# A change to a kernel

A Trainium2 kernel in raw Bass. Each change is traced through the code before it is run; then its result is given, and at the end why.

## The inputs

From the reference program:

~~~python
kernel_name = 'mk_conv_preact_d1_conv_nchw384_624409'
_drawn_inputs = setup_inputs
def setup_inputs(seed: int = 0):
    np.random.seed(seed)
    _w = jnp.asarray
    def _rec_inputs():
        import jax
        import jax.numpy as jnp
        _gk = jax.random.key(seed)
        x = -0.0001476 + 0.9999 * jax.random.normal(jax.random.fold_in(_gk, 1), (32, 384, 56, 56), jnp.float32)
        return x
    x = _rec_inputs()
    def _L0_conv_setup():
        import jax, jax.numpy as jnp
        import numpy as np
        B, C, H, W = (32, 384, 56, 56)
        key = jax.random.key(seed)
        k1, k2, k3 = jax.random.split(key, 3)
        x = jax.random.normal(k1, (B, C, H, W), dtype=jnp.float32)
        weight = jax.random.normal(k2, (C, 1, H, 1), dtype=jnp.float32) * 0.02
        bias = jax.random.normal(k3, (C,), dtype=jnp.float32)
        return {'x': x, 'weight': weight, 'bias': bias}
    _L0_conv_all = _L0_conv_setup()
    _L0_conv_in = {k: v for k, v in _L0_conv_all.items() if k in ('weight', 'bias', )}
    del _L0_conv_all
    return {
        "x": x,
        "L0_conv_weight": _L0_conv_in["weight"],
        "L0_conv_bias": _L0_conv_in["bias"],
    }
def setup_inputs(seed=0):
    import zlib
    import numpy as np
    out = dict(_drawn_inputs(seed))
    spreads = {}
    factors = {}
    for name, (base, spread) in spreads.items():
        noise = np.random.default_rng([zlib.crc32(name.encode()), seed]).standard_normal(out[name].shape)
        drawn = base * np.exp(spread * noise) if base else spread * noise
        out[name] = jnp.asarray(drawn.astype(out[name].dtype))
    for name, factor in factors.items():
        out[name] = (out[name] * factor).astype(out[name].dtype)
    return out
~~~

## The kernel

This version passes the check below.

~~~python
import itertools
from contextlib import ExitStack
import concourse.bass as bass
from concourse import mybir
ALU = mybir.AluOpType
ACT = mybir.ActivationFunctionType
AXIS = mybir.AxisListType
F32 = mybir.dt.float32
B, C, H, W = 32, 384, 56, 56
GROUPS = 32
CG = C // GROUPS
EPS = 1e-5
PAR = 2
P = 128
SIDE = P // PAR
QUARTER = SIDE // 2
LANES = ((4, 5, 6, 3), (0, 1, 2, 3))
SHARED = 3
SPARE_ROWS = ((3, QUARTER), (P - QUARTER + 3, P))
DATA = PAR * H
PIECES = ((0, P, 2, 0), (1, P, 4, 64), (35, 99, 4, 96))
WIDE = (3, P, 4)
WIDE_ROWS = 32
WIDE_SLOTS = (0, 1)
BP = 8
HALVES = 2
CH = CG // HALVES
ROW = CH * W
FREE = BP * ROW
N = BP * W
UNITS = GROUPS * B // (PAR * BP)
PER_GROUP = UNITS // GROUPS
COUNT = CG * H * W
SUBS = HALVES * BP * 2
BLOCK = SIDE * CG
TAPS = PAR * BLOCK
XS = 6
NS = 2
RS = 4
BANKS = 6
KEEP = 4
LEAD_STATS = 3
LEAD_COEF = 2
LEAD_NORM = 1
DVE_CH = (0, 2, 4, 6, 8, 10)
ACT_CH = (1, 3, 5, 7, 9, 11)
def row_of(i):
    q, g, j = i // QUARTER, i % QUARTER // 4, i % 4
    return 8 * LANES[q][j] + g
def is_data(p):
    return not (p % 4 == 3 and any(a <= p < b for a, b in SPARE_ROWS))
def through(channels, u, c):
    return u * len(channels) + sum(k <= c for k in channels)
def build(nc, x, wide, taps, bias, out):
    with ExitStack() as ctx:
        def sb(name, shape):
            return ctx.enter_context(nc.sbuf_tensor(name, shape, F32))
        def psum(name, shape):
            return ctx.enter_context(nc.psum_tensor(name, shape, F32))
        def sem(name):
            return ctx.enter_context(nc.semaphore(name))
        xt = sb("xt", [P, XS, HALVES, FREE])
        xn = sb("xn", [P, NS, HALVES, FREE])
        kept = sb("kept", [P, KEEP, N])
        runs = sb("runs", [P, 2, TAPS])
        bias_all = sb("bias_all", [P, C])
        neg_mean = sb("neg_mean", [P, P])
        avg = sb("avg", [P, P])
        avg_dev = sb("avg_dev", [P, P])
        eps = sb("eps", [P, 1])
        warm = sb("warm", [P, 1])
        three_halves = sb("three_halves", [P, BP])
        st = sb("st", [P, RS, HALVES, BP, 6])
        mpart = sb("mpart", [P, BP, 2])
        msum = sb("msum", [P, RS, BP])
        nmean = sb("nmean", [P, RS, BP])
        dev = sb("dev", [P, RS, SUBS])
        var = sb("var", [P, RS, BP])
        std = sb("std", [P, RS, BP])
        r0 = sb("r0", [P, RS, BP])
        hv = sb("hv", [P, BP])
        newt = sb("newt", [P, BP])
        rstd = sb("rstd", [P, RS, BP])
        shift = sb("shift", [P, RS, BP])
        conv = [psum(f"conv{p}", [P, 512]) for p in range(BANKS)]
        p_mean = psum("p_mean", [P, 512])
        p_var = psum("p_var", [P, 512])
        slot_zeroed = [sem(f"slot_zeroed{s}") for s in range(XS)]
        x_loaded = [[sem(f"x_loaded{s}_{h}") for h in range(HALVES)] for s in range(XS)]
        out_stored = [[sem(f"out_stored{s}_{h}") for h in range(HALVES)] for s in range(XS)]
        taps_loaded = [sem(f"taps_loaded{s}") for s in range(2)]
        bias_loaded = sem("bias_loaded")
        consts_set = sem("consts_set")
        runs_zeroed = sem("runs_zeroed")
        taps_laid = sem("taps_laid")
        pool_link = sem("pool_link")
        stats_ready = sem("stats_ready")
        msum_ready = sem("msum_ready")
        mean_ready = sem("mean_ready")
        nmean_ready = sem("nmean_ready")
        dev_ready = sem("dev_ready")
        pvar_ready = sem("pvar_ready")
        var_ready = sem("var_ready")
        std_ready = sem("std_ready")
        r0_ready = sem("r0_ready")
        coef_ready = sem("coef_ready")
        norm_ready = sem("norm_ready")
        conv_ready = sem("conv_ready")
        dve_taken = sem("dve_taken")
        act_evicted = sem("act_evicted")
        pool_added = sem("pool_added")
        def channel_of(tile, slot, c):
            half = tile[0:P, slot, c // CH, :].rearrange("k (b c w) -> k b c w", b=BP, c=CH)
            return half[:, :, c % CH, :]
        def bias_of(u, c):
            k = u // PER_GROUP * CG + c
            return bias_all[:, k:k + 1]
        def kept_of(u, c):
            return kept[:, (through(ACT_CH, u, c) - 1) % KEEP, :].rearrange("k (b w) -> k b w", b=BP)
        def bank(c):
            return conv[c % BANKS][:, 0:N]
        def bank_bw(c):
            return bank(c).rearrange("k (b w) -> k b w", b=BP)
        block = ctx.enter_context(nc.Block())
        @block.sync
        def _(sp):
            def load(n, h):
                if n >= UNITS:
                    return
                slot = n % XS
                if n >= XS:
                    sp.wait_ge(out_stored[slot][h], 16 * len(PIECES) * (n // XS))
                for a, b, step, row in PIECES[:2]:
                    sp.dma_start(xt[a:b:step, slot, h, :], x[n, row:row + len(range(a, b, step)), h, :]
                                 ).then_inc(x_loaded[slot][h], 16)
                if n in WIDE_SLOTS:
                    a, b, step = WIDE
                    sp.dma_start(xt[a:b:step, slot, h, :], wide[n, :, h, :]).then_inc(x_loaded[slot][h], 16)
                else:
                    a, b, step, row = PIECES[2]
                    sp.dma_start(xt[a:b:step, slot, h, :], x[n, row:DATA, h, :]).then_inc(x_loaded[slot][h], 16)
            def load_taps(g):
                sp.dma_start(runs[0:SIDE, g % 2, 0:BLOCK], taps[g]).then_inc(taps_loaded[g % 2], 16)
            def store(u, h):
                last = (h + 1) * CH - 1
                sp.wait_ge(dve_taken, through(DVE_CH, u, last))
                sp.wait_ge(pool_added, through(ACT_CH, u, last))
                for a, b, step, row in PIECES:
                    sp.dma_start(out[u, row:row + len(range(a, b, step)), h, :], xt[a:b:step, u % XS, h, :]
                                 ).then_inc(out_stored[u % XS][h], 16)
            for h in range(HALVES):
                load(0, h)
            for h in range(HALVES):
                load(1, h)
            sp.wait_ge(runs_zeroed, 1)
            load_taps(0)
            sp.dma_start(bias_all[:], bias).then_inc(bias_loaded, 16)
            for n in range(2, XS):
                sp.wait_ge(slot_zeroed[n], 1)
                for h in range(HALVES):
                    load(n, h)
                if n == 3:
                    load_taps(1)
            for u in range(UNITS):
                for h in range(HALVES):
                    store(u, h)
                    g = u // PER_GROUP + 2
                    if h == 1 and u % PER_GROUP == PER_GROUP - 1 and g < GROUPS:
                        load_taps(g)
                    if u >= 1:
                        load(u - 1 + XS, h)
            for s in range(XS):
                for h in range(HALVES):
                    sp.wait_ge(out_stored[s][h], 16 * len(PIECES) * len(range(s, UNITS, XS)))
        @block.gpsimd
        def _(pool):
            link = itertools.count(1)
            def chained(ins):
                ins.then_inc(pool_link, 1)
                pool.wait_ge(pool_link, next(link))
            part = 1.0 / (H * SUBS // BP)
            for m, value in ((neg_mean, -part), (avg, 1.0 / COUNT), (avg_dev, part)):
                chained(nc.gpsimd.memset(m[:], 0.0))
                for par in range(PAR):
                    side = slice(par * SIDE, (par + 1) * SIDE)
                    chained(nc.gpsimd.memset(m[side, side], value))
                for a, b in SPARE_ROWS:
                    chained(nc.gpsimd.memset(m[:, a:b:4], 0.0))
            nc.gpsimd.memset(three_halves[:], 1.5).then_inc(consts_set, 1)
            pool.wait_ge(consts_set, 2)
            nc.gpsimd.memset(xt[:, 4, :, :], 0.0).then_inc(slot_zeroed[4], 1)
            def add_means(n):
                r = n % RS
                pool.wait_ge(stats_ready, n + 1)
                chained(nc.gpsimd.tensor_tensor(
                    mpart[:], st[:, r, 0, :, :].rearrange("k b (e f) -> k b e f", e=2)[:, :, :, 1],
                    st[:, r, 1, :, :].rearrange("k b (e f) -> k b e f", e=2)[:, :, :, 1], ALU.add))
                nc.gpsimd.tensor_tensor(msum[:, r, :], mpart[:, :, 0], mpart[:, :, 1], ALU.add
                                        ).then_inc(msum_ready, 1)
            def deviations(n):
                r = n % RS
                pool.wait_ge(nmean_ready, n + 1)
                d = dev[:, r, :].rearrange("k (h b e) -> k h b e", h=HALVES, b=BP)
                for h in range(HALVES):
                    means = st[:, r, h, :, :].rearrange("k b (e f) -> k b e f", e=2)[:, :, :, 1]
                    nm = nmean[:, r, :].rearrange("k (b o) -> k b o", o=1).broadcast_to([P, BP, 2])
                    ins = nc.gpsimd.tensor_tensor(d[:, h], means, nm, ALU.add)
                    ins.then_inc(pool_link, 1)
                    top = next(link)
                pool.wait_ge(pool_link, top)
                nc.gpsimd.tensor_tensor(dev[:, r, :], dev[:, r, :], dev[:, r, :], ALU.mult).then_inc(dev_ready, 1)
            def newton(n):
                r = n % RS
                pool.wait_ge(var_ready, n + 1)
                chained(nc.gpsimd.tensor_scalar(hv[:], var[:, r, :], EPS, -0.5, ALU.add, ALU.mult))
                pool.wait_ge(r0_ready, n + 1)
                chained(nc.gpsimd.tensor_tensor(newt[:], r0[:, r, :], r0[:, r, :], ALU.mult))
                chained(nc.gpsimd.tensor_tensor(newt[:], newt[:], hv[:], ALU.mult))
                chained(nc.gpsimd.tensor_tensor(newt[:], newt[:], three_halves[:], ALU.add))
                chained(nc.gpsimd.tensor_tensor(rstd[:, r, :], newt[:], r0[:, r, :], ALU.mult))
                nc.gpsimd.tensor_tensor(shift[:, r, :], nmean[:, r, :], rstd[:, r, :], ALU.mult
                                        ).then_inc(coef_ready, 1)
            def add_x(u, c):
                pool.wait_ge(act_evicted, through(ACT_CH, u, c))
                cell = channel_of(xt, u % XS, c)
                nc.gpsimd.tensor_tensor(cell, cell, kept_of(u, c), ALU.add).then_inc(pool_added, 1)
            for n in range(LEAD_COEF):
                add_means(n)
                deviations(n)
                newton(n)
            add_means(LEAD_COEF)
            nc.gpsimd.memset(xt[:, 5, :, :], 0.0).then_inc(slot_zeroed[5], 1)
            for u in range(UNITS):
                n = u + LEAD_COEF
                add_x(u, ACT_CH[0])
                if n < UNITS:
                    deviations(n)
                for c in ACT_CH[1:4]:
                    add_x(u, c)
                if n < UNITS:
                    newton(n)
                add_x(u, ACT_CH[4])
                if n + 1 < UNITS:
                    add_means(n + 1)
                add_x(u, ACT_CH[5])
        @block.vector
        def _(dve):
            nc.vector.memset(eps[:], EPS).then_inc(consts_set, 1)
            nc.vector.memset(runs[:], 0.0).then_inc(runs_zeroed, 1)
            def stats(n, k0, k1):
                for k in range(k0, k1):
                    h, b = k // BP, k % BP
                    if b == 0:
                        dve.wait_ge(x_loaded[n % XS][h], 16 * len(PIECES) * (n // XS + 1))
                    ins = nc.vector.bn_stats(st[:, n % RS, h, b, :], xt[0:P, n % XS, h, b * ROW:(b + 1) * ROW])
                if k1 == HALVES * BP:
                    ins.then_inc(stats_ready, 1)
            def lay_out(g):
                dve.wait_ge(taps_loaded[g % 2], 16 * (g // 2 + 1))
                src = runs[0:SIDE, g % 2, 0:BLOCK].rearrange("k (t j c) -> k t j c", j=4, c=CG)
                dst = runs[SIDE:P, g % 2, BLOCK:TAPS].rearrange("k (t j c) -> k t j c", j=4, c=CG)
                nc.vector.tensor_copy(dst[:, :, 0:SHARED, :], src[:, :, 0:SHARED, :])
                nc.vector.tensor_copy(dst[:, 0:8, SHARED, :], src[:, 8:16, SHARED, :]).then_inc(taps_laid, 1)
            def add_vars(n):
                dve.wait_ge(pvar_ready, n + 1)
                parts = p_var[:, n % RS * SUBS:(n % RS + 1) * SUBS]
                nc.vector.tensor_reduce(var[:, n % RS, :], parts.rearrange("k (h b e) -> k b h e", h=HALVES, b=BP),
                                        AXIS.XY, ALU.add).then_inc(var_ready, 1)
            def invert(n):
                dve.wait_ge(std_ready, n + 1)
                nc.vector.reciprocal(r0[:, n % RS, :], std[:, n % RS, :]).then_inc(r0_ready, 1)
            def take(u, c):
                dve.wait_ge(conv_ready, u * CG + c + 1)
                cell = channel_of(xt, u % XS, c)
                nc.vector.scalar_tensor_tensor(out=cell, in0=bank_bw(c), scalar=bias_of(u, c), in1=cell,
                                               op0=ALU.add, op1=ALU.add).then_inc(dve_taken, 1)
            ALL = HALVES * BP
            stats(0, 0, ALL)
            stats(1, 0, ALL // 2)
            add_vars(0)
            stats(1, ALL // 2, ALL * 3 // 4)
            invert(0)
            stats(1, ALL * 3 // 4, ALL)
            lay_out(0)
            stats(2, 0, ALL // 2)
            add_vars(1)
            stats(2, ALL // 2, ALL * 3 // 4)
            invert(1)
            stats(2, ALL * 3 // 4, ALL)
            dve.wait_ge(bias_loaded, 16)
            ends = (3, 6, 8, 11, 13, 16)
            for u in range(UNITS):
                for k, c in enumerate(DVE_CH):
                    if u + LEAD_STATS < UNITS:
                        stats(u + LEAD_STATS, ends[k - 1] if k else 0, ends[k])
                    take(u, c)
                    if k == 1 and u % PER_GROUP == PER_GROUP - 1 and u + 1 < UNITS:
                        lay_out((u + 1) // PER_GROUP)
                    if u + LEAD_COEF < UNITS:
                        if k == 3:
                            add_vars(u + LEAD_COEF)
                        if k == 4:
                            invert(u + LEAD_COEF)
        @block.scalar
        def _(act):
            def negmean(n):
                act.wait_ge(mean_ready, n + 1)
                nc.scalar.copy(nmean[:, n % RS, :], p_mean[:, n % RS * BP:(n % RS + 1) * BP]
                               ).then_inc(nmean_ready, 1)
            def root(n):
                act.wait_ge(var_ready, n + 1)
                nc.scalar.activation(std[:, n % RS, :], var[:, n % RS, :], ACT.Sqrt, bias=eps[:, 0:1]
                                     ).then_inc(std_ready, 1)
            def normalize(n, b0, b1):
                if b0 == 0:
                    act.wait_ge(coef_ready, n + 1)
                    if n >= NS:
                        act.wait_ge(conv_ready, (n - NS + 1) * CG)
                for b in range(b0, b1):
                    part = slice(b * ROW, (b + 1) * ROW)
                    ins = nc.scalar.activation(xn[:, n % NS, :, part], xt[0:P, n % XS, :, part], ACT.Identity,
                                               scale=rstd[:, n % RS, b:b + 1], bias=shift[:, n % RS, b:b + 1])
                if b1 == BP:
                    ins.then_inc(norm_ready, 1)
            def evict(u, c):
                act.wait_ge(conv_ready, u * CG + c + 1)
                if through(ACT_CH, u, c) > KEEP:
                    act.wait_ge(pool_added, through(ACT_CH, u, c) - KEEP)
                nc.scalar.activation(kept_of(u, c), bank_bw(c), ACT.Identity, bias=bias_of(u, c)
                                     ).then_inc(act_evicted, 1)
            for n in (2, 3):
                nc.scalar.memzero(xt[:, n, :, :]).then_inc(slot_zeroed[n], 1)
            act.wait_ge(consts_set, 2)
            nc.scalar.activation(warm[:], eps[:], ACT.Sqrt)
            negmean(0)
            root(0)
            negmean(1)
            normalize(0, 0, 2)
            root(1)
            normalize(0, 2, BP)
            act.wait_ge(bias_loaded, 16)
            for u in range(UNITS):
                n, m = u + LEAD_NORM, u + LEAD_COEF
                if n < UNITS:
                    normalize(n, 0, 2)
                evict(u, ACT_CH[0])
                if m < UNITS:
                    negmean(m)
                if n < UNITS:
                    normalize(n, 2, 4)
                evict(u, ACT_CH[1])
                if n < UNITS:
                    normalize(n, 4, 5)
                evict(u, ACT_CH[2])
                if n < UNITS:
                    normalize(n, 5, 7)
                evict(u, ACT_CH[3])
                if m < UNITS:
                    root(m)
                if n < UNITS:
                    normalize(n, 7, BP)
                for c in ACT_CH[4:]:
                    evict(u, c)
        @block.tensor
        def _(pe):
            def mean(n):
                pe.wait_ge(msum_ready, n + 1)
                nc.tensor.matmul(p_mean[:, n % RS * BP:(n % RS + 1) * BP], neg_mean[:], msum[:, n % RS, :],
                                 start=True, stop=True).then_inc(mean_ready, 1)
            def variance(n):
                r = n % RS
                dst = p_var[:, r * SUBS:(r + 1) * SUBS]
                squares = st[:, r].rearrange("k h b (e f) -> k (h b e) f", e=2)[:, :, 2]
                pe.wait_ge(dev_ready, n + 1)
                nc.tensor.matmul(dst, avg[:], squares, start=True, stop=False)
                nc.tensor.matmul(dst, avg_dev[:], dev[:, r, :], start=False, stop=True).then_inc(pvar_ready, 1)
            def convolve(u, c):
                if c == 0:
                    pe.wait_ge(norm_ready, u + 1)
                    if u % PER_GROUP == 0:
                        pe.wait_ge(taps_laid, u // PER_GROUP + 1)
                before = u * CG + c - BANKS
                if before >= 0:
                    v, k = before // CG, before % CG
                    if k in DVE_CH:
                        pe.wait_ge(dve_taken, through(DVE_CH, v, k))
                    else:
                        pe.wait_ge(act_evicted, through(ACT_CH, v, k))
                lay = runs[:, u // PER_GROUP % 2, :].rearrange("k (m c) -> k m c", c=CG)
                nc.tensor.matmul(bank(c), lay[:, :, c], channel_of(xn, u % NS, c), start=True, stop=True
                                 ).then_inc(conv_ready, 1)
            pe.wait_ge(consts_set, 2)
            for n in range(LEAD_COEF):
                mean(n)
                variance(n)
            for u in range(UNITS):
                n = u + LEAD_COEF
                for c in range(CG):
                    convolve(u, c)
                    if n < UNITS:
                        if c == 2:
                            mean(n)
                        if c == 5:
                            variance(n)
def kernel(x, L0_conv_weight, L0_conv_bias):
    import numpy as np
    import concourse.bacc as bacc
    from concourse.bass_utils import run_bass_kernel_spmd
    x = np.asarray(x)
    rows = np.array([row_of(p % SIDE) for a, b, step, _ in PIECES for p in range(a, b, step)])
    sides = np.array([p // SIDE for a, b, step, _ in PIECES for p in range(a, b, step)])
    xs = x.reshape(PER_GROUP, BP, PAR, GROUPS, HALVES, CH, H, W).transpose(3, 0, 2, 6, 4, 1, 5, 7)
    xs = np.ascontiguousarray(xs).reshape(UNITS, PAR, H, HALVES, FREE)
    placed = xs[:, sides, rows]
    held = [is_data(p) for p in range(*WIDE)]
    wide = np.zeros((len(WIDE_SLOTS), WIDE_ROWS, HALVES, FREE), np.float32)
    wide[:, held] = placed[list(WIDE_SLOTS), PIECES[2][3]:]
    w = np.asarray(L0_conv_weight).reshape(GROUPS, CG, H)
    side_rows = np.array([row_of(i) for i in range(SIDE)])
    lag = (side_rows[:, None] - side_rows[None, :]) % H
    ws = np.take(w, lag, axis=2).transpose(0, 2, 3, 1)
    ws = np.where(np.array([is_data(i) for i in range(SIDE)])[:, None], ws, np.float32(0))
    ws = np.ascontiguousarray(ws).reshape(GROUPS, SIDE, BLOCK)
    bs = np.zeros((P, C), np.float32)
    bs[[is_data(p) for p in range(P)]] = np.asarray(L0_conv_bias)
    nc = bacc.Bacc("TRN2", target_bir_lowering=False, num_devices=1)
    arrays = {"x": placed, "wide": wide, "taps": ws, "bias": bs}
    aps = [nc.dram_tensor(k, a.shape, F32, kind="ExternalInput").ap() for k, a in arrays.items()]
    out = nc.dram_tensor("out", (UNITS, DATA, HALVES, FREE), F32, kind="ExternalOutput").ap()
    build(nc, *aps, out)
    got = run_bass_kernel_spmd(nc, [arrays], core_ids=[0]).results[0]["out"]
    y = np.empty((UNITS, PAR, H, HALVES, FREE), np.float32)
    y[:, sides, rows] = got
    got = y.reshape(GROUPS, PER_GROUP, PAR, H, HALVES, BP, CH, W).transpose(1, 5, 2, 0, 4, 6, 3, 7)
    return np.ascontiguousarray(got).reshape(B, C, H, W)
~~~

## The check

Each version is built for the chip and then run in the instruction-level simulator with its race detector on. The run must end, and the outputs must be finite and agree with the reference within bounds. A version can fail by a data race, a semaphore race, a deadlock, NaN or inf, wrong values, a read of memory that it has not written, or a refusal by the build. The simulator fills memory that was never written with NaN and refuses most reads of bytes that still belong to an earlier tile.

## Change 1, to the kernel above

~~~diff
--- before.py
+++ after.py
@@ -34,6 +34,11 @@
 SUBS = HALVES * BP * 2
 BLOCK = SIDE * CG
 TAPS = PAR * BLOCK
+COPIES = 4
+SPARED_TAPS = QUARTER * 3 // 4 * CG
+FULL_TAPS = QUARTER * CG
+HALF_TAPS = (SPARED_TAPS, FULL_TAPS)
+SPARED_QUARTER = (0, 1)
 XS = 6
 NS = 2
 RS = 4
@@ -51,7 +56,7 @@
     return not (p % 4 == 3 and any(a <= p < b for a, b in SPARE_ROWS))
 def through(channels, u, c):
     return u * len(channels) + sum(k <= c for k in channels)
-def build(nc, x, wide, taps, bias, out):
+def build(nc, firsts, seconds, wide_firsts, wide_second, bias, out):
     with ExitStack() as ctx:
         def sb(name, shape):
             return ctx.enter_context(nc.sbuf_tensor(name, shape, F32))
@@ -59,7 +64,8 @@
             return ctx.enter_context(nc.psum_tensor(name, shape, F32))
         def sem(name):
             return ctx.enter_context(nc.semaphore(name))
-        xt = sb("xt", [P, XS, HALVES, FREE])
+        xt_even = sb("xt_even", [P, XS // 2, HALVES, FREE + FULL_TAPS])
+        xt_odd = sb("xt_odd", [P, XS // 2, HALVES, FREE])
         xn = sb("xn", [P, NS, HALVES, FREE])
         kept = sb("kept", [P, KEEP, N])
         runs = sb("runs", [P, 2, TAPS])
@@ -88,7 +94,6 @@
         slot_zeroed = [sem(f"slot_zeroed{s}") for s in range(XS)]
         x_loaded = [[sem(f"x_loaded{s}_{h}") for h in range(HALVES)] for s in range(XS)]
         out_stored = [[sem(f"out_stored{s}_{h}") for h in range(HALVES)] for s in range(XS)]
-        taps_loaded = [sem(f"taps_loaded{s}") for s in range(2)]
         bias_loaded = sem("bias_loaded")
         consts_set = sem("consts_set")
         runs_zeroed = sem("runs_zeroed")
@@ -109,8 +114,13 @@
         dve_taken = sem("dve_taken")
         act_evicted = sem("act_evicted")
         pool_added = sem("pool_added")
-        def channel_of(tile, slot, c):
-            half = tile[0:P, slot, c // CH, :].rearrange("k (b c w) -> k b c w", b=BP, c=CH)
+        def slot_of(u):
+            tile = xt_odd if u % 2 else xt_even
+            return tile[:, u % XS // 2, :, :]
+        def x_of(u, part=slice(0, FREE)):
+            return slot_of(u)[:, :, part]
+        def channel_of(values, c):
+            half = values[:, c // CH, :].rearrange("k (b c w) -> k b c w", b=BP, c=CH)
             return half[:, :, c % CH, :]
         def bias_of(u, c):
             k = u // PER_GROUP * CG + c
@@ -130,43 +140,36 @@
                 slot = n % XS
                 if n >= XS:
                     sp.wait_ge(out_stored[slot][h], 16 * len(PIECES) * (n // XS))
+                source, width = (seconds[n // 2, h], FREE) if n % 2 else (firsts[h][n // 2], FREE + HALF_TAPS[h])
                 for a, b, step, row in PIECES[:2]:
-                    sp.dma_start(xt[a:b:step, slot, h, :], x[n, row:row + len(range(a, b, step)), h, :]
+                    sp.dma_start(slot_of(n)[a:b:step, h, 0:width], source[row:row + len(range(a, b, step))]
                                  ).then_inc(x_loaded[slot][h], 16)
                 if n in WIDE_SLOTS:
                     a, b, step = WIDE
-                    sp.dma_start(xt[a:b:step, slot, h, :], wide[n, :, h, :]).then_inc(x_loaded[slot][h], 16)
+                    source = wide_second[h] if n % 2 else wide_firsts[h][:]
+                    sp.dma_start(slot_of(n)[a:b:step, h, 0:width], source).then_inc(x_loaded[slot][h], 16)
                 else:
                     a, b, step, row = PIECES[2]
-                    sp.dma_start(xt[a:b:step, slot, h, :], x[n, row:DATA, h, :]).then_inc(x_loaded[slot][h], 16)
-            def load_taps(g):
-                sp.dma_start(runs[0:SIDE, g % 2, 0:BLOCK], taps[g]).then_inc(taps_loaded[g % 2], 16)
+                    sp.dma_start(slot_of(n)[a:b:step, h, 0:width], source[row:DATA]).then_inc(x_loaded[slot][h], 16)
             def store(u, h):
                 last = (h + 1) * CH - 1
                 sp.wait_ge(dve_taken, through(DVE_CH, u, last))
                 sp.wait_ge(pool_added, through(ACT_CH, u, last))
                 for a, b, step, row in PIECES:
-                    sp.dma_start(out[u, row:row + len(range(a, b, step)), h, :], xt[a:b:step, u % XS, h, :]
+                    sp.dma_start(out[u, row:row + len(range(a, b, step)), h, :], x_of(u)[a:b:step, h, :]
                                  ).then_inc(out_stored[u % XS][h], 16)
             for h in range(HALVES):
                 load(0, h)
             for h in range(HALVES):
                 load(1, h)
-            sp.wait_ge(runs_zeroed, 1)
-            load_taps(0)
             sp.dma_start(bias_all[:], bias).then_inc(bias_loaded, 16)
             for n in range(2, XS):
                 sp.wait_ge(slot_zeroed[n], 1)
                 for h in range(HALVES):
                     load(n, h)
-                if n == 3:
-                    load_taps(1)
             for u in range(UNITS):
                 for h in range(HALVES):
                     store(u, h)
-                    g = u // PER_GROUP + 2
-                    if h == 1 and u % PER_GROUP == PER_GROUP - 1 and g < GROUPS:
-                        load_taps(g)
                     if u >= 1:
                         load(u - 1 + XS, h)
             for s in range(XS):
@@ -188,7 +191,7 @@
                     chained(nc.gpsimd.memset(m[:, a:b:4], 0.0))
             nc.gpsimd.memset(three_halves[:], 1.5).then_inc(consts_set, 1)
             pool.wait_ge(consts_set, 2)
-            nc.gpsimd.memset(xt[:, 4, :, :], 0.0).then_inc(slot_zeroed[4], 1)
+            nc.gpsimd.memset(slot_of(4), 0.0).then_inc(slot_zeroed[4], 1)
             def add_means(n):
                 r = n % RS
                 pool.wait_ge(stats_ready, n + 1)
@@ -220,23 +223,43 @@
                 chained(nc.gpsimd.tensor_tensor(rstd[:, r, :], newt[:], r0[:, r, :], ALU.mult))
                 nc.gpsimd.tensor_tensor(shift[:, r, :], nmean[:, r, :], rstd[:, r, :], ALU.mult
                                         ).then_inc(coef_ready, 1)
+            def lay_out(g, h):
+                u = g * PER_GROUP
+                pool.wait_ge(x_loaded[u % XS][h], 16 * len(PIECES) * (u // XS + 1))
+                for par in range(PAR):
+                    side = slice(par * SIDE, (par + 1) * SIDE)
+                    q = SPARED_QUARTER[par] if h == 0 else 1 - SPARED_QUARTER[par]
+                    at = par * BLOCK + q * FULL_TAPS
+                    dst = runs[side, g % 2, at:at + FULL_TAPS].rearrange("k (t c) -> k t c", c=4 * CG)
+                    src = slot_of(u)[side, h, FREE:FREE + HALF_TAPS[h]].rearrange("k (t c) -> k t c", t=QUARTER // 4)
+                    nc.gpsimd.tensor_copy(dst[:, :, 0:HALF_TAPS[h] // (QUARTER // 4)], src).then_inc(taps_laid, 1)
             def add_x(u, c):
                 pool.wait_ge(act_evicted, through(ACT_CH, u, c))
-                cell = channel_of(xt, u % XS, c)
+                cell = channel_of(x_of(u), c)
                 nc.gpsimd.tensor_tensor(cell, cell, kept_of(u, c), ALU.add).then_inc(pool_added, 1)
             for n in range(LEAD_COEF):
                 add_means(n)
                 deviations(n)
+                if n == 0:
+                    pool.wait_ge(runs_zeroed, 1)
+                    for h in range(HALVES):
+                        lay_out(0, h)
                 newton(n)
             add_means(LEAD_COEF)
-            nc.gpsimd.memset(xt[:, 5, :, :], 0.0).then_inc(slot_zeroed[5], 1)
+            nc.gpsimd.memset(slot_of(5), 0.0).then_inc(slot_zeroed[5], 1)
             for u in range(UNITS):
                 n = u + LEAD_COEF
                 add_x(u, ACT_CH[0])
                 if n < UNITS:
                     deviations(n)
-                for c in ACT_CH[1:4]:
-                    add_x(u, c)
+                next_group = u % PER_GROUP == PER_GROUP - 1 and u + 1 < UNITS
+                add_x(u, ACT_CH[1])
+                if next_group:
+                    lay_out((u + 1) // PER_GROUP, 0)
+                add_x(u, ACT_CH[2])
+                if next_group:
+                    lay_out((u + 1) // PER_GROUP, 1)
+                add_x(u, ACT_CH[3])
                 if n < UNITS:
                     newton(n)
                 add_x(u, ACT_CH[4])
@@ -252,15 +275,9 @@
                     h, b = k // BP, k % BP
                     if b == 0:
                         dve.wait_ge(x_loaded[n % XS][h], 16 * len(PIECES) * (n // XS + 1))
-                    ins = nc.vector.bn_stats(st[:, n % RS, h, b, :], xt[0:P, n % XS, h, b * ROW:(b + 1) * ROW])
+                    ins = nc.vector.bn_stats(st[:, n % RS, h, b, :], x_of(n)[:, h, b * ROW:(b + 1) * ROW])
                 if k1 == HALVES * BP:
                     ins.then_inc(stats_ready, 1)
-            def lay_out(g):
-                dve.wait_ge(taps_loaded[g % 2], 16 * (g // 2 + 1))
-                src = runs[0:SIDE, g % 2, 0:BLOCK].rearrange("k (t j c) -> k t j c", j=4, c=CG)
-                dst = runs[SIDE:P, g % 2, BLOCK:TAPS].rearrange("k (t j c) -> k t j c", j=4, c=CG)
-                nc.vector.tensor_copy(dst[:, :, 0:SHARED, :], src[:, :, 0:SHARED, :])
-                nc.vector.tensor_copy(dst[:, 0:8, SHARED, :], src[:, 8:16, SHARED, :]).then_inc(taps_laid, 1)
             def add_vars(n):
                 dve.wait_ge(pvar_ready, n + 1)
                 parts = p_var[:, n % RS * SUBS:(n % RS + 1) * SUBS]
@@ -271,7 +288,7 @@
                 nc.vector.reciprocal(r0[:, n % RS, :], std[:, n % RS, :]).then_inc(r0_ready, 1)
             def take(u, c):
                 dve.wait_ge(conv_ready, u * CG + c + 1)
-                cell = channel_of(xt, u % XS, c)
+                cell = channel_of(x_of(u), c)
                 nc.vector.scalar_tensor_tensor(out=cell, in0=bank_bw(c), scalar=bias_of(u, c), in1=cell,
                                                op0=ALU.add, op1=ALU.add).then_inc(dve_taken, 1)
             ALL = HALVES * BP
@@ -281,7 +298,6 @@
             stats(1, ALL // 2, ALL * 3 // 4)
             invert(0)
             stats(1, ALL * 3 // 4, ALL)
-            lay_out(0)
             stats(2, 0, ALL // 2)
             add_vars(1)
             stats(2, ALL // 2, ALL * 3 // 4)
@@ -294,8 +310,6 @@
                     if u + LEAD_STATS < UNITS:
                         stats(u + LEAD_STATS, ends[k - 1] if k else 0, ends[k])
                     take(u, c)
-                    if k == 1 and u % PER_GROUP == PER_GROUP - 1 and u + 1 < UNITS:
-                        lay_out((u + 1) // PER_GROUP)
                     if u + LEAD_COEF < UNITS:
                         if k == 3:
                             add_vars(u + LEAD_COEF)
@@ -318,7 +332,7 @@
                         act.wait_ge(conv_ready, (n - NS + 1) * CG)
                 for b in range(b0, b1):
                     part = slice(b * ROW, (b + 1) * ROW)
-                    ins = nc.scalar.activation(xn[:, n % NS, :, part], xt[0:P, n % XS, :, part], ACT.Identity,
+                    ins = nc.scalar.activation(xn[:, n % NS, :, part], x_of(n, part), ACT.Identity,
                                                scale=rstd[:, n % RS, b:b + 1], bias=shift[:, n % RS, b:b + 1])
                 if b1 == BP:
                     ins.then_inc(norm_ready, 1)
@@ -329,7 +343,7 @@
                 nc.scalar.activation(kept_of(u, c), bank_bw(c), ACT.Identity, bias=bias_of(u, c)
                                      ).then_inc(act_evicted, 1)
             for n in (2, 3):
-                nc.scalar.memzero(xt[:, n, :, :]).then_inc(slot_zeroed[n], 1)
+                nc.scalar.memzero(slot_of(n)).then_inc(slot_zeroed[n], 1)
             act.wait_ge(consts_set, 2)
             nc.scalar.activation(warm[:], eps[:], ACT.Sqrt)
             negmean(0)
@@ -378,7 +392,7 @@
                 if c == 0:
                     pe.wait_ge(norm_ready, u + 1)
                     if u % PER_GROUP == 0:
-                        pe.wait_ge(taps_laid, u // PER_GROUP + 1)
+                        pe.wait_ge(taps_laid, COPIES * (u // PER_GROUP + 1))
                 before = u * CG + c - BANKS
                 if before >= 0:
                     v, k = before // CG, before % CG
@@ -387,7 +401,7 @@
                     else:
                         pe.wait_ge(act_evicted, through(ACT_CH, v, k))
                 lay = runs[:, u // PER_GROUP % 2, :].rearrange("k (m c) -> k m c", c=CG)
-                nc.tensor.matmul(bank(c), lay[:, :, c], channel_of(xn, u % NS, c), start=True, stop=True
+                nc.tensor.matmul(bank(c), lay[:, :, c], channel_of(xn[:, u % NS, :, :], c), start=True, stop=True
                                  ).then_inc(conv_ready, 1)
             pe.wait_ge(consts_set, 2)
             for n in range(LEAD_COEF):
@@ -412,22 +426,37 @@
     xs = x.reshape(PER_GROUP, BP, PAR, GROUPS, HALVES, CH, H, W).transpose(3, 0, 2, 6, 4, 1, 5, 7)
     xs = np.ascontiguousarray(xs).reshape(UNITS, PAR, H, HALVES, FREE)
     placed = xs[:, sides, rows]
-    held = [is_data(p) for p in range(*WIDE)]
-    wide = np.zeros((len(WIDE_SLOTS), WIDE_ROWS, HALVES, FREE), np.float32)
-    wide[:, held] = placed[list(WIDE_SLOTS), PIECES[2][3]:]
     w = np.asarray(L0_conv_weight).reshape(GROUPS, CG, H)
     side_rows = np.array([row_of(i) for i in range(SIDE)])
-    lag = (side_rows[:, None] - side_rows[None, :]) % H
-    ws = np.take(w, lag, axis=2).transpose(0, 2, 3, 1)
-    ws = np.where(np.array([is_data(i) for i in range(SIDE)])[:, None], ws, np.float32(0))
-    ws = np.ascontiguousarray(ws).reshape(GROUPS, SIDE, BLOCK)
+    lag = (rows[:, None] - side_rows[None, :]) % H
+    ws = np.take(w, lag, axis=2).transpose(0, 2, 3, 1).reshape(GROUPS, DATA, PAR, QUARTER, CG)
+    plain = [j for j in range(QUARTER) if j % 4 < 3]
+    firsts = []
+    for h in range(HALVES):
+        taps = np.zeros((GROUPS, DATA, HALF_TAPS[h]), np.float32)
+        for par in range(PAR):
+            q = SPARED_QUARTER[par] if h == 0 else 1 - SPARED_QUARTER[par]
+            mine = sides == par
+            part = ws[:, mine, q][:, :, plain] if h == 0 else ws[:, mine, q]
+            taps[:, mine] = part.reshape(GROUPS, mine.sum(), HALF_TAPS[h])
+        firsts.append(np.ascontiguousarray(np.concatenate([placed[0::2, :, h], taps], axis=2)))
+    seconds = np.ascontiguousarray(placed[1::2].transpose(0, 2, 1, 3))
+    held = [is_data(p) for p in range(*WIDE)]
+    def widened(piece):
+        out = np.zeros((WIDE_ROWS,) + piece.shape[1:], np.float32)
+        out[held] = piece
+        return out
+    wide_firsts = [widened(f[0, PIECES[2][3]:]) for f in firsts]
+    wide_second = np.stack([widened(seconds[0, h, PIECES[2][3]:]) for h in range(HALVES)])
     bs = np.zeros((P, C), np.float32)
     bs[[is_data(p) for p in range(P)]] = np.asarray(L0_conv_bias)
     nc = bacc.Bacc("TRN2", target_bir_lowering=False, num_devices=1)
-    arrays = {"x": placed, "wide": wide, "taps": ws, "bias": bs}
-    aps = [nc.dram_tensor(k, a.shape, F32, kind="ExternalInput").ap() for k, a in arrays.items()]
+    arrays = {"first0": firsts[0], "first1": firsts[1], "seconds": seconds, "wide_first0": wide_firsts[0],
+              "wide_first1": wide_firsts[1], "wide_second": wide_second, "bias": bs}
+    ap = {k: nc.dram_tensor(k, a.shape, F32, kind="ExternalInput").ap() for k, a in arrays.items()}
     out = nc.dram_tensor("out", (UNITS, DATA, HALVES, FREE), F32, kind="ExternalOutput").ap()
-    build(nc, *aps, out)
+    build(nc, (ap["first0"], ap["first1"]), ap["seconds"], (ap["wide_first0"], ap["wide_first1"]),
+          ap["wide_second"], ap["bias"], out)
     got = run_bass_kernel_spmd(nc, [arrays], core_ids=[0]).results[0]["out"]
     y = np.empty((UNITS, PAR, H, HALVES, FREE), np.float32)
     y[:, sides, rows] = got
~~~

### Trace

1. Hunks in order.
- Constants: `COPIES`=4, `SPARED_TAPS`=24·12=288, `FULL_TAPS`=384, `HALF_TAPS`, `SPARED_QUARTER`.
- `build` signature: new DRAM inputs.
- `xt` splits into `xt_even` [128,3,2,2688+384] and `xt_odd` [128,3,2,2688].
- `taps_loaded` is removed.
- `slot_of`, `x_of` and a new `channel_of` are added.
- `load`: even units carry taps after `FREE`. `load_taps` and SP's `runs_zeroed` wait are removed. `store` reads `x_of`.
- Pool memsets use `slot_of(4)`, `slot_of(5)`.
- Pool gains `lay_out(g, h)`: slot tail to `runs`, `taps_laid` +1 per copy. `add_x` is re-viewed.
- DVE loses `lay_out`. `stats` and `take` are re-viewed.
- ACT `normalize` and `memzero` are re-viewed.
- PE waits `taps_laid >= 4(g+1)`.
- Host builds `firsts`, `seconds`, `wide_firsts`, `wide_second`.

2. Numbers: UNITS=64, PER_GROUP=2, FREE=2688, BLOCK=768. `slot_of(u)` indexes `u % XS // 2`: u=0 even[0], 1 odd[0], 4 even[2], 6 even[0], 62 even[1], 63 odd[1]. XS is even, so parity and slot agree with `n % XS`. The first unit of each group, 2g, is always even.

3. SBUF per partition: `xt_even` 73,728 B, `xt_odd` 64,512, `xn` 43,008, `kept` 7,168, `runs` 12,288, `bias_all` 1,536, three matrices 1,536, `st` 1,536, `dev` 512, smaller tiles about 1,100. Total about 206,900 B. The Trainium skill, "SBUF — State Buffer", gives about 208 KiB (212,992 B) usable, leaving roughly 6,000 B.

4. Shapes. h=0: width 2976, `firsts[0]` rows 2688+288. h=1: width 3072. Pieces hold 64, 32 and 16 rows, 112 in all, which equals DATA. `wide_firsts[h]` is [32, width] against `3:128:4`, 32 partitions. Three DMAs per load remain, so `16 * len(PIECES)` holds. In `lay_out`, `dst` is [64,8,48], `src` is [64,8,36] or [64,8,48], and `dst` is cut to `HALF_TAPS[h] // 8` = 36 or 48. Both operands are SBUF fp32 and start at partition 0 or 64 together, legal for GpSimd.

5. First writers of the tail bytes. Slot 0: `wide_firsts[h]` covers all `p%4==3` partitions to `width`, zero on spare rows. Slots 2 and 4: `memzero(slot_of(2))` and `memset(slot_of(4))` cover all 3072 columns. For h=0 columns 2976..3071 of slot 0 stay unwritten, and `src` stops at `FREE + 288`. Spare rows are never reloaded after that, so their taps stay zero.

6. Values. Side 0, h=0: q=0, output columns 0..31, where `p%4==3` is spare; `plain` drops them and the zero from `memset(runs)` stays. Side 0, h=1: q=1, full. Side 1, h=0: q=1, partitions 96..127, spare at `p%4==3`. Side 1, h=1: q=0, full. `lag` uses `rows` of the contraction partition against `side_rows`, as `lay[:, :, c]` needs. The old code filled side 0's spare columns; those feed only spare output partitions, which `store` skips. `at` = 0, 384, 1152, 768 stays inside TAPS=1536.

7. `runs` first write: `pool.wait_ge(runs_zeroed, 1)` precedes `lay_out(0, h)`, and the DVE memset is the first thing after `eps`. Closed by that wait.

8. Tail read after load: `x_loaded[u % XS][h] >= 48·(u//6+1)`. g=1: slot 2, 48. g=3: slot 0, 96. g=31: u=62, slot 2, 528. The next load to that slot waits on `out_stored` of the same unit, so no later increment fills the count early.

9. Does the next load overwrite the tail while `lay_out` reads? `load(2g+6, h)` waits `out_stored` for unit 2g, whose `store` waits `pool_added >= through(ACT_CH, 2g, last)`. `add_x(2g, ACT_CH[0])` waits `act_evicted`, `evict` waits `conv_ready` for unit 2g, and `convolve(2g, 0)` waits `taps_laid >= 4(g+1)`. The chain ends on the completion of all four copies.

10. Does `lay_out(g+1)` overwrite `runs[(g+1)%2]` while PE reads group g-1? It runs at u=2g+1 after `add_x(u, ACT_CH[1])`, which waits `act_evicted` for channel 3 of unit 2g+1, which waits `conv_ready >= 12u+4`. The Trainium skill, "TensorE: Matmul & The Clock Gate", states matmuls complete in program order, so unit 2g-1 is finished. The earlier Pool write of the same bytes (g-1) is ordered through `taps_laid`, PE, ACT and `act_evicted`. For g+1=1 the earlier writer is the memset of step 7.

11. `taps_laid` waits. g=0: 4; g=31: 128. Can group g+1's increments meet `4(g+1)`? They are issued only after `act_evicted` of unit 2g+1, which follows PE passing that wait. Only group g's four copies can reach the value, and it needs all four.

12. Pool neighbours. The copies read tail columns and write `runs`; `add_x` touches columns below `FREE`, `newton` and `deviations` touch `hv`, `newt`, `dev`. The four copies write disjoint partition or column ranges. Their increments go to `taps_laid`, so the `link` count is unchanged. No read-after-write among them.

13. Deadlock. Prologue: `lay_out(0, h)` needs `x_loaded[0][h]`, issued by SP with no wait, and `runs_zeroed`. `deviations(0)` before it needs PE's `mean(0)`, which does not need taps. Loop: at u odd, unit u+1 must be loaded. Units up to 5 load in the prologue, with `slot_zeroed[4]` early; `slot_zeroed[5]` precedes the Pool loop. Later, unit u+1 loads in SP iteration u-4, depending only on stores of units u-5 and u-4. PE's `convolve(u+1, 0)` waits for copies that sit between `add_x` calls of unit u, all reachable. The last call is u=61, g=31; u=63 is excluded by `u + 1 < UNITS`.

14. Removed waits: SP's `runs_zeroed` guarded only `load_taps`; DVE's `taps_loaded` guarded its copies and, through `taps_laid`, PE's reads of the loaded taps. SP no longer touches `runs`. `bias_all` load still precedes its waits.

15. Re-viewed accesses. `x_of(u)` is [128,2,2688] with step 3072 between halves on even slots. `channel_of` takes one contiguous 2688 half. `normalize` reads [128,2,336] against the same `xn` shape. `memzero(slot_of(n))` spans a contiguous 6144 or 5376 floats, ordered before the loads by `slot_zeroed`.

16. No fault was found. The riskiest new access is the tail read in `lay_out` against `load(2g+6, h)`, closed by `pe.wait_ge(taps_laid, COPIES * (u // PER_GROUP + 1))` at the head of the chain in step 9. SBUF margin is the second concern and fits. The version should pass.

Verdict before the run: it passes the check (chance of passing: 82 in 100).

### Result

The version failed with a data race.

~~~text
RaceCondition: Serialization hazard (Pool instruction with Q7 core 4 reading SBUF partitions 64-79 then Pool instruction with Q7 core 0 reading SBUF partitions 64-79): the earlier instruction is Pool instruction #27 and engine Pool is only synchronized with Pool instructions through #26 when the current instruction issues; two Q7 cores both reading, or both writing, the same 16 SBUF partitions at the same time can corrupt data and hang the Pool engine (seen on trn2 hardware). Make the Pool engine wait for the earlier instruction's completion before it issues the current one.
Earlier instruction:
I-1252 :  PL TensorTensor wait:S[pool_link]>=18 out=[dt.float32@dev_set:[[128, 128], [1, 32]]] in=[dt.float32@dev_set:[[128, 128], [1, 32]], dt.float32@dev_set:[[128, 128], [1, 32]]] op=AluOpType.mult  update:S[dev_ready]++1
Current instruction:
I-1256 :  PL TensorCopy out=[dt.float32@runs_set+197760:[[3072, 64], [48, 8], [1, 36]]] in=[dt.float32@xt_even_set+1182336:[[18432, 64], [1, 288]]]  update:S[taps_laid]++1
~~~

## Trying a fix

The message pairs the square in `deviations(0)` (wait `pool_link` >= 18, update `dev_ready`), reading all 128 partitions, with the h=0, par=1 copy in `lay_out`: 1182336 = 64·18432 + 2688 puts its source at partition 64. Cores count from the operand's start, so partitions 64-79 belong to core 4, then to core 0. Nothing makes Pool wait for the square, #27. The change's `.then_inc(taps_laid, 1)` copies, left unwaited, set this off. The opposite switch, from a par=1 copy to `newton` or `add_x`, has the same gap. Each copy must finish before Pool continues: the par=0 wait also finishes everything before it, and the par=1 wait protects what follows. The count is `COPIES * g + h * PAR + par + 1`. Waiting inside `lay_out` covers the prologue and every later group.

~~~diff
--- before.py
+++ after.py
@@ -234,4 +234,5 @@
                     src = slot_of(u)[side, h, FREE:FREE + HALF_TAPS[h]].rearrange("k (t c) -> k t c", t=QUARTER // 4)
                     nc.gpsimd.tensor_copy(dst[:, :, 0:HALF_TAPS[h] // (QUARTER // 4)], src).then_inc(taps_laid, 1)
+                    pool.wait_ge(taps_laid, COPIES * g + h * PAR + par + 1)
             def add_x(u, c):
                 pool.wait_ge(act_evicted, through(ACT_CH, u, c))
~~~

Both switches between start partitions 0 and 64 now have a completed Pool instruction between them, in the prologue and the loop. The counts run 1 to 128 in program order, only Pool raises `taps_laid`, and each later increment follows the wait, so no semaphore race or deadlock is added. No memory is added. The remaining risk is a second fault in the new tail reads or the host layout that the first message hid; recounting shows none. Chance of passing: 90 in 100.

The patched version passed the check.

The patched version passes, so the missing Pool waits explain the report; it was not run on a chip. The patch cures the fault and gives up overlap behind each copy. "Each copy must finish before Pool continues" is too broad: in the prologue the h=0, `par`=1 and h=1, `par`=0 waits part no pair on shared partitions, since the last wait covers `newton`. No other place needs mending: the `memset(m[side, side], value)` lines are already `chained`.

## Why change 1 failed

The deciding rule comes from the message: two Q7 cores may not both read, or both write, the same 16 partitions unordered, even in different tensors. The Trainium skill, "GPSIMD Engine Reference", states that consecutive Pool instructions are no barrier between cores.

The original kernel's `memset(m[side, side], value)` also starts at partition 64 for the second side, but `chained` waits on `pool_link` before and after it.

The message reports that the hazard can corrupt data and hang the Pool engine, as seen on trn2 hardware.

The trace in hindsight. Step 12 went wrong. It compared Pool neighbours by bytes only and closed with "No read-after-write among them." It assumed that disjoint addresses make unwaited Pool instructions safe, and never asked which Q7 core serves which partitions. Step 4 noticed that the operands "start at partition 0 or 64 together, legal for GpSimd" and stopped at legality.

The printed code held the sign. Every earlier Pool instruction starting at partition 64 was `chained`, while the new copies carried `.then_inc(taps_laid, 1)` with no Pool wait behind it. The loop's h=0 and h=1 `par`=1 copies likewise come after an `add_x` over all 128 partitions with no completion wait, likely the same hazard (not run without the waits). The patched version waits there too.

The counts in steps 2, 3, 8 and 11 hold on recount; the SBUF total is 206,888 B. Step 16 inherited the error and ranked the tail overwrite as the main risk. Step 6 also misread the old code: the old host's `np.where` with `is_data` zeroed side 0's spare columns, so they held zeros and not taps.

To carry over. When two Pool compute instructions start at different partitions and different Q7 cores so both read, or both write, the same 16 partitions, check that a Pool wait covering the earlier one's completion, or an explicit drain, stands between them. The race detector's message counts two cores reading, or two writing, the same 16 partitions as a hazard even when the bytes differ.
